# Window attention: reordering of the denominator write-back and the attention-output matmuls, and a second PSUM bank for the projection in the last block

A Trainium2 kernel in raw Bass, reviewed for correctness before it was run.

## The reference

~~~python
import numpy as np
import jax
import jax.numpy as jnp
def _softmax(x, axis=-1):
    return jax.nn.softmax(x, axis=axis)
def _gelu(x):
    return jax.nn.gelu(x, approximate=True)
def _silu(x):
    return jax.nn.silu(x)
def _sigmoid(x):
    return jax.nn.sigmoid(x)
def _layernorm(x, axis=-1, eps=1e-05):
    m = jnp.mean(x, axis=axis, keepdims=True)
    v = jnp.var(x, axis=axis, keepdims=True)
    return (x - m) / jnp.sqrt(v + eps)
def _scatter_add(tgt, idx, src, axis=0):
    return tgt.at[idx].add(src)
def _segment_sum(src, seg, n):
    return jax.ops.segment_sum(src, seg, n)
kernel_name = 'mk_conv_preact_d1_conv_nhwc384_r2_fe2ccc'
def setup_inputs(seed: int=0):
    np.random.seed(seed)
    _w = jnp.asarray
    def _rec_inputs():
        import jax
        import jax.numpy as jnp
        _gk = jax.random.key(seed)
        x = -0.0001204 + 0.9999 * jax.random.normal(jax.random.fold_in(_gk, 1), (8, 56, 88, 192), jnp.float32)
        return x
    x = _rec_inputs()
    def _L0_conv_setup():
        import jax, jax.numpy as jnp
        import numpy as np
        WH, WW = (7, 11)
        NUM_HEADS = 8
        key = jax.random.key(seed)
        ks = jax.random.split(key, 5)
        B, H, W, C = (8, 56, 88, 192)
        x = jax.random.normal(ks[0], (B, H, W, C), dtype=jnp.float32)
        s = 1.0 / np.sqrt(C)
        qkv_w = jax.random.normal(ks[1], (C, 3 * C), dtype=jnp.float32) * s
        qkv_b = jax.random.normal(ks[2], (3 * C,), dtype=jnp.float32) * 0.02
        proj_w = jax.random.normal(ks[3], (C, C), dtype=jnp.float32) * s
        proj_b = jax.random.normal(ks[4], (C,), dtype=jnp.float32) * 0.02
        return {'x': x, 'qkv_w': qkv_w, 'qkv_b': qkv_b, 'proj_w': proj_w, 'proj_b': proj_b}
    _L0_conv_all = _L0_conv_setup()
    _L0_conv_in = {k: v for k, v in _L0_conv_all.items() if k in ('qkv_w', 'qkv_b', 'proj_w', 'proj_b')}
    del _L0_conv_all
    return {'x': x, 'L0_conv_qkv_w': _L0_conv_in['qkv_w'], 'L0_conv_qkv_b': _L0_conv_in['qkv_b'], 'L0_conv_proj_w': _L0_conv_in['proj_w'], 'L0_conv_proj_b': _L0_conv_in['proj_b']}
def reference(x, L0_conv_qkv_w, L0_conv_qkv_b, L0_conv_proj_w, L0_conv_proj_b):
    import jax
    import jax.numpy as jnp
    def _L0_conv_ref(x, qkv_w, qkv_b, proj_w, proj_b):
        import jax, jax.numpy as jnp
        import numpy as np
        WH, WW = (7, 11)
        NUM_HEADS = 8
        B, H, W, C = x.shape
        Wh, Ww = (WH, WW)
        nh = NUM_HEADS
        hd = C // nh
        pad_h = (Wh - H % Wh) % Wh
        pad_w = (Ww - W % Ww) % Ww
        xp = jnp.pad(x, ((0, 0), (0, pad_h), (0, pad_w), (0, 0)))
        Hp, Wp = (xp.shape[1], xp.shape[2])
        nH, nW = (Hp // Wh, Wp // Ww)
        xw = xp.reshape(B, nH, Wh, nW, Ww, C).transpose(0, 1, 3, 2, 4, 5)
        Bnw = B * nH * nW
        N = Wh * Ww
        xw = xw.reshape(Bnw, N, C)
        qkv = xw @ qkv_w + qkv_b
        q, k, v = jnp.split(qkv, 3, axis=-1)
        q = q.reshape(Bnw, N, nh, hd).transpose(0, 2, 1, 3)
        k = k.reshape(Bnw, N, nh, hd).transpose(0, 2, 1, 3)
        v = v.reshape(Bnw, N, nh, hd).transpose(0, 2, 1, 3)
        attn = jnp.einsum('bhnd,bhmd->bhnm', q, k) / jnp.sqrt(jnp.float32(hd)).astype(q.dtype)
        attn = jax.nn.softmax(attn, axis=-1)
        out = jnp.einsum('bhnm,bhmd->bhnd', attn, v)
        out = out.transpose(0, 2, 1, 3).reshape(Bnw, N, C)
        out = out @ proj_w + proj_b
        out = out.reshape(B, nH, nW, Wh, Ww, C).transpose(0, 1, 3, 2, 4, 5).reshape(B, Hp, Wp, C)
        if pad_h or pad_w:
            out = out[:, :H, :W, :]
        return out
    def _gn(v, G=32, eps=1e-05):
        B_, H_, W_, C_ = v.shape
        g = v.reshape(B_, H_, W_, G, C_ // G)
        m = jnp.mean(g, axis=(1, 2, 4), keepdims=True)
        s = jnp.var(g, axis=(1, 2, 4), keepdims=True)
        return ((g - m) / jnp.sqrt(s + eps)).reshape(v.shape)
    def _ln_c(v, eps=1e-06):
        m = jnp.mean(v, axis=-1, keepdims=True)
        s = jnp.var(v, axis=-1, keepdims=True)
        return (v - m) / jnp.sqrt(s + eps)
    def _ln_t(v, eps=1e-05):
        m = jnp.mean(v, axis=-1, keepdims=True)
        s = jnp.var(v, axis=-1, keepdims=True)
        return (v - m) / jnp.sqrt(s + eps)
    def _to_tokens(v):
        B_, H_, W_, C_ = v.shape
        return v.reshape(B_, H_ * W_, C_)
    def _from_tokens(t, like):
        return t.reshape(like.shape)
    x = x + _L0_conv_ref(_gn(x), L0_conv_qkv_w, L0_conv_qkv_b, L0_conv_proj_w, L0_conv_proj_b)
    return x
_drawn_inputs = setup_inputs
def setup_inputs(seed=0):
    import zlib
    import numpy as np
    out = dict(_drawn_inputs(seed))
    spreads = {}
    factors = {'L0_conv_qkv_b': 2.72, 'L0_conv_proj_b': 2.989}
    for name, (base, spread) in spreads.items():
        noise = np.random.default_rng([zlib.crc32(name.encode()), seed]).standard_normal(out[name].shape)
        drawn = base * np.exp(spread * noise) if base else spread * noise
        out[name] = jnp.asarray(drawn.astype(out[name].dtype))
    for name, factor in factors.items():
        out[name] = (out[name] * factor).astype(out[name].dtype)
    return out
~~~

## The kernel before

This version passed the check below.

~~~python
import math
from contextlib import ExitStack
import concourse.bass as bass
from concourse import mybir
F32 = mybir.dt.float32
F16 = mybir.dt.float16
BF16 = mybir.dt.bfloat16
ALU = mybir.AluOpType
ACT = mybir.ActivationFunctionType
AXIS = mybir.AxisListType
RMAX = bass.bass_isa.ReduceOp.max
BATCH, HEIGHT, WIDTH, CH = 8, 56, 88, 192
WIN_H, WIN_W = 7, 11
TOK = WIN_H * WIN_W
TOKE = TOK + 1
HEADS, HD = 8, 24
GROUPS, GCH = 32, 6
EPS = 1e-5
NWC = WIDTH // WIN_W
STRIPS = 2
ROWS = STRIPS * WIN_H
PART = ROWS * NWC
BLOCKS = BATCH * HEIGHT // ROWS
BLOCKS_IMG = HEIGHT // ROWS
WINS = STRIPS * NWC
PAIRS = WINS // 2
N_PAIRS = BLOCKS * PAIRS
PAIRS_IMG = BLOCKS_IMG * PAIRS
TILES = WIN_W
COLS = WINS * TOK
CA, CB = 128, CH - 128
ROW_G, NG, NJ = 32, 4, 2
AUG = HD + 1
FULL = 128
PAD = FULL - TOK
NUM = 4 * TOK
HALF = 2 * WIN_W
N_PART = HALF * GCH // 2
SAMPLES = 4 * PART
DEN_P, DEN_F = 44, 28
STEP_TILES = [(0, 2), (2, 2), (4, 2), (6, 1), (7, 1), (8, 1), (9, 1), (10, 1)]
PIECES = [(0, 4), (4, 3), (7, 2), (9, 2)]
STAT_PIECES = [(0, 6), (6, 5)]
X_LEAD = PAIRS + 2
SPLIT_LEAD = X_LEAD + 1
NORM_LEAD = SPLIT_LEAD + 1
AV_LAG = 1
NUM_LAG = 2
INV_LAG = 4
BACK_LAG = 5
O_LAG = 8
P_LAG = PAIRS + O_LAG
FIRST, END = -NORM_LEAD, N_PAIRS + P_LAG
V_BUFS, NUM_BUFS, DEN_BUFS, INV_BUFS, ROW_BUFS = 4, 8, 4, 4, 8
AUG_ONE = 32768.0
MARGIN = 4.0
BIAS_ROOM = 64.0
LOG_SHIFT = math.log(64.0)
A_HI, B_HI2, A_LO, B_LO1 = range(4)
STAT = 512 - 4 * GROUPS
HI2, LO, ONE = CH, CH + CB, 2 * CH + CB
def exists(index, limit=N_PAIRS):
    return 0 <= index < limit
def stat_groups(slot):
    out = []
    for g in range(1, BATCH):
        base = g * PAIRS_IMG
        for h, first in ((0, base - 53), (1, base - 37)):
            for n in range(GROUPS):
                at = first + n // 2
                if at < FIRST:
                    at = FIRST + (2 * (at - first) + n % 2) // 4
                if at == slot:
                    out.append((g, h, n))
    return out
M1, DEV, SQ, DEV2, M2, ROOT, NEWTON, RSTD = 21, 20, 19, 18, 17, 16, 15, 14
def image_at(slot, lead):
    g, r = divmod(slot + lead, PAIRS_IMG)
    return g if r == 0 and 1 <= g < BATCH else None
def window_attention(nc, x, qkv_w, qkv_b, proj_w, proj_b, out):
    x_rows = x.rearrange("b (s r) (w c) d -> (b s) (r w) (c d)", r=ROWS, c=WIN_W)
    x_blk = x.rearrange("b (s r) (w c) d -> (b s) w r (c d)", r=ROWS, c=WIN_W)
    out_blk = out.rearrange("b (s r) (w c) d -> (b s) w r (c d)", r=ROWS, c=WIN_W)
    den_dram = nc.dram_tensor("den_dram", (ROW_BUFS, NG, NUM), F32, kind="Internal").ap()
    with ExitStack() as ctx:
        def sb(name, shape, dt=F32):
            return ctx.enter_context(nc.sbuf_tensor(name, shape, dt))
        def sem(name):
            return ctx.enter_context(nc.semaphore(name))
        ident = sb("ident", [128, 128])
        ident16 = sb("ident16", [128, 128], F16)
        ident_aug = sb("ident_aug", [TOK, TOK], BF16)
        ones = sb("ones", [128, 128])
        wA, wB, wB_lo = sb("wA", [CA, 3 * CH]), sb("wB", [128, 3 * CH]), sb("wB_lo", [128, 3 * CH])
        bias_in, bias_lo = sb("bias_in", [128, 3 * CH]), sb("bias_lo", [128, 3 * CH])
        p32 = sb("p32", [128, NJ, CH])
        W = ("hiA", "loA", "B", "Bb")
        wqk = {k: sb(f"wqk_{k}", [128, 4, NG, ROW_G], F16) for k in W}
        wv = {k: sb(f"wv_{k}", [128, CH], F16) for k in W}
        wp_hi, wp_lo = sb("wp_hi", [128, NJ, CH], F16), sb("wp_lo", [128, NJ, CH], F16)
        bp, bp_hi, bp_lo = sb("bp", [128, CH]), sb("bp_hi", [1, CH], F16), sb("bp_lo", [1, CH], F16)
        big_parts, big_own, big = sb("big_parts", [128, 4, 3]), sb("big_own", [128, 4]), sb("big", [128, 4])
        big_inv, bp_big, scale_inv = sb("big_inv", [128, 4]), sb("bp_big", [128, 1]), sb("scale_inv", [128, 1])
        exp_scale, out_scale, exp_shift = sb("exp_scale", [128, 1]), sb("out_scale", [128, 1]), sb("exp_shift", [128, 1])
        x_stat = [sb(f"x_stat{h}", [PART, HALF, CH]) for h in range(2)]
        stat6 = [sb(f"stat6_{p}", [PART, 2, GROUPS, 6]) for p in range(2)]
        mean_all, rstd_all = sb("mean_all", [PART, BATCH * GROUPS]), sb("rstd_all", [PART, BATCH * GROUPS])
        st_sum, st_var, half_power = sb("st_sum", [PART, GROUPS]), sb("st_var", [PART, GROUPS]), sb("half_power", [PART, GROUPS])
        st_root, newton = sb("st_root", [PART, GROUPS]), sb("newton", [PART, GROUPS])
        st_dev, st_sq = sb("st_dev", [PART, 2, GROUPS, 2]), sb("st_sq", [PART, 2, GROUPS, 2])
        x_norm = [sb(f"x_norm{p}", [PART, TILES, CH]) for p in range(2)]
        x_split = [sb(f"x_split{p}", [PART, TILES, 4 * CA], F16) for p in range(2)]
        y_blk = [sb(f"y_blk{p}", [PART, TILES, CH]) for p in range(2)]
        xT = [sb(f"xT{p}", [128, 4, COLS + PAD], F16) for p in range(2)]
        oT_hi = [sb(f"oT_hi{p}", [128, NJ, TILES, PART], F16) for p in range(2)]
        oT_lo = [sb(f"oT_lo{p}", [128, NJ, TILES, PART], F16) for p in range(2)]
        def sb_qk(name):
            return sb(name, [128, 4 * TOKE + PAD], F16)
        q_hi, q_lo = sb_qk("q_hi"), sb_qk("q_lo")
        k_hi = [sb_qk(f"k_hi{p}") for p in range(2)]
        k_lo = [sb_qk(f"k_lo{p}") for p in range(2)]
        v_all = [sb(f"v_all{p}", [TOK, 2 * HEADS, ROW_G]) for p in range(V_BUFS)]
        neg_max = sb("neg_max", [TOK, 4, NG, ROW_G], BF16)
        probs = [sb(f"probs{p}", [TOK, NG, 4 * TOK]) for p in range(2)]
        num = [sb(f"num{p}", [128, NUM]) for p in range(NUM_BUFS)]
        den = [sb(f"den{p}", [DEN_P, DEN_F]) for p in range(DEN_BUFS)]
        inv = [sb(f"inv{p}", [DEN_P, DEN_F]) for p in range(DEN_BUFS)]
        inv_all = [sb(f"inv_all{p}", [128, NUM]) for p in range(INV_BUFS)]
        o32 = [sb(f"o32_{p}", [128, NUM]) for p in range(2)]
        ps_s = ctx.enter_context(nc.psum_tensor("ps_s", [128, NG, 512], F32))
        ps_q = ctx.enter_context(nc.psum_tensor("ps_q", [128, 512], F32))
        ps_k = ctx.enter_context(nc.psum_tensor("ps_k", [128, 512], F32))
        ps_a = ctx.enter_context(nc.psum_tensor("ps_a", [128, 512], F32))
        ps_b = ctx.enter_context(nc.psum_tensor("ps_b", [128, 512], F32))
        ps_k16 = ps_k[:, :].bitcast(F16)
        pe_scores, pe_scoresT, pe_max = sem("pe_scores"), sem("pe_scoresT"), sem("pe_max_added")
        pe_q, pe_k, pe_v = sem("pe_q"), sem("pe_k"), sem("pe_v")
        pe_av, pe_proj, pe_xT = sem("pe_av"), sem("pe_proj"), sem("pe_xT")
        act_k, act_exp, act_xT, act_v = sem("act_k"), sem("act_exp"), sem("act_xT"), sem("act_v")
        act_num, act_oT, act_x = sem("act_num"), sem("act_oT"), sem("act_x")
        dve_max, dve_q_hi, dve_q, dve_k = sem("dve_max"), sem("dve_q_hi"), sem("dve_q"), sem("dve_k")
        dve_inv, dve_out = sem("dve_inv"), sem("dve_out")
        pool_o, pool_oT, pool_x = sem("pool_o"), sem("pool_oT"), sem("pool_x")
        dve_centred0, dve_norm0, pool_dup = sem("dve_centred0"), sem("dve_norm0"), sem("pool_dup")
        pool_centred, pool_norm = sem("pool_centred"), sem("pool_norm")
        dma_den = [sem(f"dma_den{p}") for p in range(DEN_BUFS)]
        dma_inv = [sem(f"dma_inv{p}") for p in range(DEN_BUFS)]
        dma_inv_all = [sem(f"dma_inv_all{p}") for p in range(INV_BUFS)]
        dma_x = [[sem(f"dma_x{p}_{k}") for k in range(len(PIECES))] for p in range(2)]
        dma_y = [[sem(f"dma_y{p}_{k}") for k in range(len(PIECES))] for p in range(2)]
        dma_out = [[sem(f"dma_out{p}_{k}") for k in range(len(PIECES))] for p in range(2)]
        dma_stat = [sem(f"dma_stat{p}") for p in range(2)]
        dma_w, dma_rows, dma_bias = sem("dma_w"), sem("dma_rows"), sem("dma_bias")
        pool_const, setup_w, weights_big = sem("pool_const"), sem("setup_w"), sem("weights_big")
        setup_chain, stat_read, stat_dev = sem("setup_chain"), sem("stat_read"), sem("stat_dev")
        pe_mean, pe_var, stat_var, pool_root = sem("pe_mean"), sem("pe_var"), sem("stat_var"), sem("pool_root")
        stats_done = sem("stats_done")
        def reach(eng, semaphore, count):
            if count > 0:
                eng.wait_ge(semaphore, count)
        def parity(s):
            return (s // PAIRS) % 2
        def piece(buf, k):
            t0, n = PIECES[k]
            return buf[:, t0:t0 + n, :].rearrange("p c d -> p (c d)")
        def piece_of(rows, c, k):
            t0, n = PIECES[k]
            return rows[c, :, :, t0 * CH:(t0 + n) * CH]
        def stat_landed(g):
            return 16 * (2 * min(g + 1, 2) + 4 * max(g - 1, 0))
        def x_step(bufs, s):
            t0, n = STEP_TILES[s % PAIRS]
            return bufs[parity(s)][:, t0:t0 + n, :]
        def xT_tokens(buf, c):
            return xT[buf][:, :, 0:COLS].rearrange("p k (v c r) -> p k v c r", v=WINS, c=WIN_W)[:, :, :, c, :]
        def xT_psum(c):
            at = 4 * c * PART
            return ps_k16[:, at:at + 4 * PART].rearrange("p (k v r) -> p k v r", k=4, v=WINS)
        def oT_tokens(t, s):
            at = (s % PAIRS) * 2 * WIN_H
            return t[parity(s)][:, :, :, at:at + 2 * WIN_H].rearrange("p j c t -> p (j c) t")
        def by_column(t):
            return t[:, 0:NUM].rearrange("p (a t) -> p a t", t=2 * WIN_H)
        def scores():
            return ps_s[0:TOK, :, 0:4 * TOKE].rearrange("p g (a n) -> p g a n", a=4)[:, :, :, 0:TOK]
        def heads(t):
            return t[:, 0:4 * TOKE].rearrange("p (a n) -> p a n", a=4)[:, :, 0:TOK]
        def of_image(table, g):
            return table[:, g * GROUPS:(g + 1) * GROUPS]
        block = ctx.enter_context(nc.Block())
        @block.sync
        def _(sp):
            sp.wait_ge(pool_const, 3)
            p_rows = proj_w.rearrange("(j g d) c -> g d j c", g=NG, d=HD)
            for g in range(NG):
                sp.dma_start(p32[ROW_G * g:ROW_G * g + HD, :, :], p_rows[g, :, :, :]).then_inc(dma_rows, 16)
            b_row = qkv_b.rearrange("(a c) -> a c", a=1)
            for row in (CB, CB + ROW_G):
                sp.dma_start(bias_in[row:row + 1, :], b_row).then_inc(dma_rows, 16)
            sp.wait_ge(setup_w, 1)
            sp.dma_start(wp_hi[HD:HD + 1, 0, :], bp_hi[:, :]).then_inc(dma_bias, 16)
            sp.dma_start(wp_hi[ROW_G + HD:ROW_G + HD + 1, 0, :], bp_lo[:, :]).then_inc(dma_bias, 16)
            for i in range(FIRST, END):
                p = i - NUM_LAG
                if exists(p):
                    sp.wait_ge(act_num, p + 1)
                    reach(sp, dve_inv, p - DEN_BUFS + 1)
                    sp.dma_start(den[p % DEN_BUFS][:, :], num[p % NUM_BUFS][HD:128:ROW_G, :]).then_inc(dma_den[p % DEN_BUFS], 16)
                b = i - BACK_LAG
                if exists(b):
                    sp.wait_ge(dma_inv[b % DEN_BUFS], 16 * (b // DEN_BUFS + 1))
                    reach(sp, pool_o, b - INV_BUFS + 1)
                    for g in range(NG):
                        sp.dma_start(inv_all[b % INV_BUFS][ROW_G * g:ROW_G * (g + 1), :],
                                     den_dram[b % ROW_BUFS, g:g + 1, :].broadcast_to([ROW_G, NUM]))\
                            .then_inc(dma_inv_all[b % INV_BUFS], 16)
                d = i - INV_LAG
                if exists(d):
                    sp.wait_ge(dve_inv, d + 1)
                    reach(sp, pool_o, d - ROW_BUFS + 1)
                    sp.dma_start(den_dram[d % ROW_BUFS, :, :].rearrange("g (a e) -> (g a) e", e=DEN_F), inv[d % DEN_BUFS][:, :])\
                        .then_inc(dma_inv[d % DEN_BUFS], 16)
                c, r = divmod(i - 5, PAIRS)
                if r % 2 == 0 and 0 <= c < BLOCKS:
                    k = r // 2
                    reach(sp, dma_out[c % 2][k], 16 * (c // 2))
                    sp.dma_start(piece(y_blk[c % 2], k), piece_of(x_blk, c, k)).then_inc(dma_y[c % 2][k], 16)
                for h in range(2):
                    g, r = divmod(i + 67 - 16 * h, PAIRS_IMG)
                    if r % 3 == 0 and r <= 9 and 2 <= g < BATCH:
                        n, k = divmod(r // 3, 2)
                        t0, tiles = STAT_PIECES[k]
                        sp.wait_ge(stat_read, 2 * g + h - 1)
                        sp.dma_start(x_stat[h][:, n * TILES + t0:n * TILES + t0 + tiles, :].rearrange("p c d -> p (c d)"),
                                     x_rows[g * BLOCKS_IMG + 2 * h + n, :, t0 * CH:(t0 + tiles) * CH]).then_inc(dma_stat[h], 16)
            for p in range(2):
                for k in range(len(PIECES)):
                    sp.wait_ge(dma_out[p][k], 16 * (BLOCKS // 2))
        @block.gpsimd
        def _(pool):
            nc.gpsimd.memset(p32[:, :, :], 0.0).then_inc(pool_const, 1)
            nc.gpsimd.memset(bias_in[:, :], 0.0).then_inc(pool_const, 1)
            nc.gpsimd.memset(ident[:, :], 0.0).then_inc(pool_const, 1)
            nc.gpsimd.memset(ones[:, :], 1.0).then_inc(pool_const, 1)
            nc.gpsimd.memset(half_power[:, :], -0.5).then_inc(pool_const, 1)
            pool.wait_ge(pool_const, 5)
            nc.gpsimd.affine_select(out=ident[:, :], in_=ident[:, :], compare_op=ALU.not_equal, fill=1.0,
                                    base=0, pattern=[[-1, 128]], channel_multiplier=1).then_inc(pool_const, 1)
            for p in range(2):
                nc.gpsimd.memset(x_split[p][:, :, ONE:], 1.0)
            pool.wait_ge(weights_big, 1)
            nc.gpsimd.partition_all_reduce(big[:, :], big_own[:, :], 128, RMAX).then_inc(weights_big, 1)
            def root(g):
                pool.wait_ge(stat_var, g + 1)
                nc.gpsimd.tensor_tensor(st_root[:, :], st_var[:, :], half_power[:, :], ALU.pow).then_inc(pool_root, 1)
            root(0)
            def of_group(table, g, n):
                return of_image(table, g).unsqueeze(1).unsqueeze(3).broadcast_to([PART, n, GROUPS, GCH])
            for i in range(FIRST, END):
                o = i - O_LAG
                if exists(o):
                    pool.wait_ge(dma_inv_all[o % INV_BUFS], NG * 16 * (o // INV_BUFS + 1))
                    nc.gpsimd.tensor_tensor(o32[o % 2][:, :], num[o % NUM_BUFS][:, :], inv_all[o % INV_BUFS][:, :], ALU.mult)\
                        .then_inc(pool_o, 1)
                n = i + NORM_LEAD
                if exists(n) and n >= PAIRS:
                    g = n // PAIRS_IMG
                    if n % PAIRS_IMG == 0 or n == PAIRS:
                        pool.wait_ge(stats_done, g + 1)
                    if n % 2 == 0:
                        pool.wait_ge(dma_x[parity(n)][n % PAIRS // 2], 16 * (n // PAIRS // 2 + 1))
                    tiles = STEP_TILES[n % PAIRS][1]
                    x4 = x_step(x_norm, n).rearrange("p c (g k) -> p c g k", k=GCH)
                    nc.gpsimd.tensor_tensor(x4, x4, of_group(mean_all, g, tiles), ALU.subtract).then_inc(pool_centred, 1)
                    pool.wait_ge(pool_centred, n - PAIRS + 1)
                    nc.gpsimd.tensor_tensor(x4, x4, of_group(rstd_all, g, tiles), ALU.mult).then_inc(pool_norm, 1)
                x_s = i + SPLIT_LEAD
                if exists(x_s):
                    pool.wait_ge(act_x, x_s + 1)
                    xs = x_step(x_split, x_s)
                    nc.gpsimd.tensor_copy(xs[:, :, HI2:LO], xs[:, :, CA:CH])
                    nc.gpsimd.tensor_tensor(xs[:, :, LO:ONE], x_step(x_norm, x_s), xs[:, :, 0:CH], ALU.subtract)\
                        .then_inc(pool_x, 1)
                if exists(o):
                    pool.wait_ge(act_oT, o + 1)
                    nc.gpsimd.tensor_tensor(oT_tokens(oT_lo, o), by_column(o32[o % 2]), oT_tokens(oT_hi, o),
                                            ALU.subtract).then_inc(pool_oT, 1)
                g = image_at(i, ROOT)
                if g is not None:
                    root(g)
        @block.scalar
        def _(act):
            nc.scalar.dma_start(wA[:, :], qkv_w[0:CA, :]).then_inc(dma_w, 16)
            nc.scalar.dma_start(wB[0:CB, :], qkv_w[CA:CH, :]).then_inc(dma_w, 16)
            nc.scalar.dma_start(wB[CB:128, :], qkv_w[CA:CH, :]).then_inc(dma_w, 16)
            nc.scalar.dma_start(bp[:, :], proj_b.rearrange("(a c) -> a c", a=1).broadcast_to([128, CH])).then_inc(dma_w, 16)
            def load_half(g, h):
                reach(act, stat_read, 2 * g + h - 1)
                for n in range(2):
                    nc.scalar.dma_start(x_stat[h][:, n * TILES:(n + 1) * TILES, :].rearrange("p c d -> p (c d)"),
                                        x_rows[g * BLOCKS_IMG + 2 * h + n, :, :], max_dma_last_dim=2112)\
                        .then_inc(dma_stat[h], 16)
            def load_x(c, k):
                reach(act, pool_x, PAIRS * (c - 2) + 2 * k + 2)
                nc.scalar.dma_start(piece(x_norm[c % 2], k), piece_of(x_blk, c, k)).then_inc(dma_x[c % 2][k], 16)
            def store_y(c, k):
                act.wait_ge(dve_out, PAIRS * c + 2 * k + 2)
                nc.scalar.dma_start(piece_of(out_blk, c, k), piece(y_blk[c % 2], k)).then_inc(dma_out[c % 2][k], 16)
            for h in range(2):
                load_half(0, h)
            for c in range(2):
                for k in range(len(PIECES)):
                    load_x(c, k)
            load_half(1, 0)
            load_half(1, 1)
            for i in range(FIRST, END):
                p = i - NUM_LAG
                if exists(p):
                    act.wait_ge(pe_av, p + 1)
                    reach(act, pool_o, p - NUM_BUFS + 1)
                    nc.scalar.activation(num[p % NUM_BUFS][:, :], ps_a[:, 0:NUM], ACT.Copy).then_inc(act_num, 1)
                x_s = i - 1 + X_LEAD
                if exists(x_s):
                    act.wait_ge(pe_xT, x_s + 1)
                    t0, n = STEP_TILES[x_s % PAIRS]
                    for c in range(n):
                        last = nc.scalar.activation(xT_tokens(parity(x_s), t0 + c), xT_psum(c), ACT.Copy)
                    last.then_inc(act_xT, 1)
                x_s = i + SPLIT_LEAD
                if exists(x_s):
                    if x_s < PAIRS:
                        act.wait_ge(dve_norm0, 1)
                    else:
                        act.wait_ge(pool_norm, x_s - PAIRS + 1)
                    nc.scalar.activation(x_step(x_split, x_s)[:, :, 0:CH], x_step(x_norm, x_s), ACT.Copy)\
                        .then_inc(act_x, 1)
                v = i + 1
                if exists(v):
                    act.wait_ge(pe_v, v + 1)
                    nc.scalar.activation(v_all[v % V_BUFS][:, :, 0:HD],
                                         ps_a[0:TOK, 0:2 * CH].rearrange("p (h d) -> p h d", d=HD), ACT.Copy)\
                        .then_inc(act_v, 1)
                k = i + 1
                if exists(k):
                    act.wait_ge(pe_k, k + 1)
                    nc.scalar.activation(heads(k_hi[k % 2]), heads(ps_k), ACT.Copy).then_inc(act_k, 1)
                o = i - O_LAG
                if exists(o):
                    act.wait_ge(pool_o, o + 1)
                    reach(act, pe_proj, o // PAIRS * PAIRS - PAIRS)
                    nc.scalar.activation(oT_tokens(oT_hi, o), by_column(o32[o % 2]), ACT.Copy).then_inc(act_oT, 1)
                if exists(i):
                    act.wait_ge(pe_scoresT, i + 1)
                    reach(act, pe_av, i - 1)
                    nc.scalar.activation(probs[i % 2][:, :, :].rearrange("p g (a n) -> p g a n", a=4), scores(),
                                         ACT.Exp, bias=exp_shift[0:TOK, :], scale=exp_scale[0:TOK, :])\
                        .then_inc(act_exp, 1)
                c, r = divmod(i + 18, PAIRS)
                if r % 2 == 0 and 2 <= c < BLOCKS:
                    load_x(c, r // 2)
                c, r = divmod(i - P_LAG - 2, PAIRS)
                if r % 2 == 0 and 0 <= c < BLOCKS:
                    store_y(c, r // 2)
            store_y(BLOCKS - 1, 3)
        @block.vector
        def _(dve):
            chained = [0]
            def link(instruction):
                chained[0] += 1
                instruction.then_inc(setup_chain, 1)
                dve.wait_ge(setup_chain, chained[0])
            tt, ts, copy = nc.vector.tensor_tensor, nc.vector.tensor_scalar, nc.vector.tensor_copy
            memset = nc.vector.memset
            def group_stats(g, h, n):
                if n == 0:
                    dve.wait_ge(dma_stat[h], stat_landed(g))
                last = nc.vector.bn_stats(stat6[g % 2][:, h, n, :], x_stat[h][:, :, GCH * n:GCH * (n + 1)])
                if n == GROUPS - 1:
                    last.then_inc(stat_read, 1)
            def parts(g):
                return stat6[g % 2][:, :, :, :].rearrange("p h g (e t) -> p h g e t", e=2)
            def mean(g):
                dve.wait_ge(pe_mean, g + 1)
                sums = ps_q[0:PART, STAT:STAT + 4 * GROUPS].rearrange("p (h g e) -> p g h e", h=2, e=2)
                link(nc.vector.tensor_reduce(st_sum[:, :], sums, AXIS.XY, ALU.add))
                link(ts(of_image(mean_all, g), st_sum[:, :], 1.0 / SAMPLES, None, ALU.mult))
            def deviations(g):
                for h in range(2):
                    last = tt(st_dev[:, h, :, :], parts(g)[:, h, :, :, 1],
                              of_image(mean_all, g).unsqueeze(2).broadcast_to([PART, GROUPS, 2]), ALU.subtract)
                link(last)
            def square(g):
                link(tt(st_sq[:, :, :, :], st_dev[:, :, :, :], st_dev[:, :, :, :], ALU.mult))
            def second_moments(g):
                for h in range(2):
                    last = nc.vector.scalar_tensor_tensor(out=st_dev[:, h, :, :], in0=st_sq[:, h, :, :], scalar=float(N_PART),
                                                          in1=parts(g)[:, h, :, :, 2], op0=ALU.mult, op1=ALU.add)
                last.then_inc(stat_dev, 1)
            def variance(g):
                dve.wait_ge(pe_var, g + 1)
                sums = ps_q[0:PART, STAT:STAT + 4 * GROUPS].rearrange("p (h g e) -> p g h e", h=2, e=2)
                link(nc.vector.tensor_reduce(st_sum[:, :], sums, AXIS.XY, ALU.add))
                ts(st_var[:, :], st_sum[:, :], 1.0 / (SAMPLES * N_PART), EPS, ALU.mult, ALU.add).then_inc(stat_var, 1)
            def newton_step(g):
                dve.wait_ge(pool_root, g + 1)
                dve.wait_ge(stat_var, g + 1)
                link(tt(newton[:, :], st_root[:, :], st_root[:, :], ALU.mult))
                link(tt(newton[:, :], newton[:, :], st_var[:, :], ALU.mult))
            def newton_root(g):
                link(ts(newton[:, :], newton[:, :], -0.5, 1.5, ALU.mult, ALU.add))
                tt(of_image(rstd_all, g), st_root[:, :], newton[:, :], ALU.mult).then_inc(stats_done, 1)
            memset(exp_shift[:, :], LOG_SHIFT)
            memset(neg_max[:, :, :, :], 0.0)
            for p in range(V_BUFS):
                memset(v_all[p][:, :, HD + 1:], 0.0)
                memset(v_all[p][:, :, HD:HD + 1], 1.0)
            for k in W:
                memset(wqk[k][:, :, :, :], 0.0)
            for t in (q_hi, q_lo, *k_hi, *k_lo):
                memset(t[:, :], 0.0)
            for p in range(2):
                memset(xT[p][:, :, COLS:], 0.0)
            link(memset(big_parts[:, :, :], 0.0))
            def magnitude(kind, n, t):
                return nc.vector.tensor_reduce(big_parts[:, kind, n:n + 1], t, AXIS.X, ALU.max, apply_absolute_value=True)
            dve.wait_ge(dma_w, 4 * 16)
            dve.wait_ge(dma_rows, 6 * 16)
            for kind in range(3):
                cols = slice(kind * CH, (kind + 1) * CH)
                magnitude(kind, 0, wA[:, cols])
                magnitude(kind, 1, wB[:, cols])
                last = magnitude(kind, 2, bias_in[:, cols])
            magnitude(3, 0, p32[:, :, :].rearrange("p j c -> p (j c)"))
            last = nc.vector.tensor_reduce(bp_big[:, :], bp[:, :], AXIS.X, ALU.max, apply_absolute_value=True)
            link(last)
            link(ts(big_parts[:, 0:3, 2:3], big_parts[:, 0:3, 2:3], 1.0 / BIAS_ROOM, None, ALU.mult))
            link(nc.vector.tensor_reduce(big_own[:, :], big_parts[:, :, :], AXIS.X, ALU.max))
            link(ts(big_own[:, :], big_own[:, :], 1e-30, None, ALU.max))
            ts(big_own[:, 0:2], big_own[:, 0:2], MARGIN, None, ALU.mult).then_inc(weights_big, 1)
            for h in range(2):
                for n in range(GROUPS):
                    group_stats(0, h, n)
            mean(0)
            deviations(0)
            square(0)
            second_moments(0)
            variance(0)
            newton_step(0)
            newton_root(0)
            for k in range(len(PIECES)):
                dve.wait_ge(dma_x[0][k], 16)
            dve.wait_ge(stats_done, 1)
            x4 = x_norm[0][:, :, :].rearrange("p c (g k) -> p c g k", k=GCH)
            def of_group(table):
                return of_image(table, 0).unsqueeze(1).unsqueeze(3).broadcast_to([PART, TILES, GROUPS, GCH])
            tt(x4, x4, of_group(mean_all), ALU.subtract).then_inc(dve_centred0, 1)
            dve.wait_ge(dve_centred0, 1)
            tt(x4, x4, of_group(rstd_all), ALU.mult).then_inc(dve_norm0, 1)
            dve.wait_ge(weights_big, 2)
            link(nc.vector.reciprocal(scale_inv[:, :], big[:, 2:3]))
            link(ts(bp_big[:, :], bp_big[:, :], 1.0 / BIAS_ROOM, None, ALU.mult))
            link(tt(bp_big[:, :], bp_big[:, :], scale_inv[:, :], ALU.mult))
            link(tt(big[:, 3:4], big[:, 3:4], bp_big[:, :], ALU.max))
            link(tt(out_scale[:, :], big[:, 2:3], big[:, 3:4], ALU.mult))
            link(nc.vector.reciprocal(scale_inv[:, :], out_scale[:, :]))
            link(ts(bp[:, :], bp[:, :], scale_inv[:, :], None, ALU.mult))
            link(copy(bp_hi[:, :], bp[0:1, :]))
            link(tt(bp_lo[:, :], bp[0:1, :], bp_hi[:, :], ALU.subtract))
            link(nc.vector.reciprocal(big_inv[:, :], big[:, :]))
            link(tt(exp_scale[:, :], big[:, 0:1], big[:, 1:2], ALU.mult))
            link(ts(exp_scale[:, :], exp_scale[:, :], float(HD) ** -0.5, None, ALU.mult))
            for kind in range(3):
                cols = slice(kind * CH, (kind + 1) * CH)
                for w in (wA, wB, bias_in):
                    last = ts(w[:, cols], w[:, cols], big_inv[:, kind:kind + 1], None, ALU.mult)
            link(ts(p32[:, :, :], p32[:, :, :], big_inv[:, 3:4], None, ALU.mult))
            def spread(t, rows=slice(0, 128)):
                return t[rows, :, :, :].rearrange("p a g e -> p (a g) e")[:, :, 0:HD]
            def by_head(w, rows=slice(0, 128)):
                return w[rows, 0:2 * CH].rearrange("p (h d) -> p h d", d=HD)
            top, low, r64, r96 = slice(0, CB), slice(CB, 128), slice(CB, CB + ROW_G), slice(CB + ROW_G, 128)
            v = slice(2 * CH, 3 * CH)
            copy(spread(wqk["hiA"]), by_head(wA))
            copy(wv["hiA"][:, :], wA[:, v])
            copy(spread(wqk["Bb"]), by_head(wB))
            copy(wv["Bb"][:, :], wB[:, v])
            copy(wp_hi[:, :, :], p32[:, :, :])
            copy(spread(wqk["B"], top), by_head(wB, top))
            link(copy(wv["B"][top, :], wB[top, v]))
            tt(spread(wqk["loA"]), by_head(wA), spread(wqk["hiA"]), ALU.subtract)
            tt(wv["loA"][:, :], wA[:, v], wv["hiA"][:, :], ALU.subtract)
            tt(wp_lo[:, :, :], p32[:, :, :], wp_hi[:, :, :], ALU.subtract).then_inc(setup_w, 1)
            tt(spread(wqk["B"], low), by_head(wB, low), spread(wqk["Bb"], low), ALU.subtract)
            link(tt(wv["B"][low, :], wB[low, v], wv["Bb"][low, :], ALU.subtract))
            copy(spread(wqk["Bb"], low), by_head(bias_in, low))
            link(copy(wv["Bb"][low, :], bias_in[low, v]))
            tt(bias_lo[r96, 0:2 * CH].rearrange("p (h d) -> p h d", d=HD), by_head(bias_in, r96), spread(wqk["Bb"], r96), ALU.subtract)
            link(tt(bias_lo[r96, v], bias_in[r96, v], wv["Bb"][r96, :], ALU.subtract))
            copy(spread(wqk["Bb"], r96), by_head(bias_lo, r96))
            copy(wv["Bb"][r96, :], bias_lo[r96, v])
            link(memset(wqk["Bb"][CB:CB + 1, 2:4, :, HD:HD + 1], AUG_ONE))
            dve.wait_ge(pool_const, 6)
            copy(ident16[:, :], ident[:, :])
            ts(ident_aug[:, :], ident[0:TOK, 0:TOK], 1.0 / AUG_ONE, None, ALU.mult).then_inc(setup_w, 1)
            for i in range(FIRST, END):
                if exists(i):
                    dve.wait_ge(pe_scores, i + 1)
                    nc.vector.tensor_reduce(neg_max[:, :, :, HD:HD + 1].rearrange("p a g e -> p g (a e)"),
                                            scores(), AXIS.X, ALU.max, negate=True).then_inc(dve_max, 1)
                r = i - P_LAG
                if exists(r):
                    dve.wait_ge(pe_proj, r + 1)
                    if r % 2 == 0:
                        dve.wait_ge(dma_y[parity(r)][r % PAIRS // 2], 16 * (r // PAIRS // 2 + 1))
                    y = x_step(y_blk, r)
                    nc.vector.scalar_tensor_tensor(
                        out=y, in0=ps_b[0:PART, 0:STEP_TILES[r % PAIRS][1] * CH].rearrange("p (c d) -> p c d", d=CH),
                        scalar=out_scale[0:PART, :], in1=y, op0=ALU.mult, op1=ALU.add).then_inc(dve_out, 1)
                if exists(i):
                    dve.wait_ge(pe_max, i + 1)
                    tt(heads(q_lo), heads(ps_q), heads(q_hi), ALU.subtract).then_inc(dve_q, 1)
                k = i + 1
                if exists(k):
                    dve.wait_ge(act_k, k + 1)
                    tt(heads(k_lo[k % 2]), heads(ps_k), heads(k_hi[k % 2]), ALU.subtract).then_inc(dve_k, 1)
                d = i - INV_LAG
                if exists(d):
                    dve.wait_ge(dma_den[d % DEN_BUFS], 16 * (d // DEN_BUFS + 1))
                    reach(dve, dma_inv[d % DEN_BUFS], 16 * (d // DEN_BUFS))
                    nc.vector.reciprocal(inv[d % DEN_BUFS][:, :], den[d % DEN_BUFS][:, :]).then_inc(dve_inv, 1)
                for job in stat_groups(i):
                    group_stats(*job)
                q = i + 1
                if exists(q):
                    dve.wait_ge(pe_q, q + 1)
                    copy(heads(q_hi), heads(ps_q)).then_inc(dve_q_hi, 1)
                if image_at(i, M1) is not None:
                    mean(image_at(i, M1))
                if image_at(i, DEV) is not None:
                    deviations(image_at(i, DEV))
                if image_at(i, SQ) is not None:
                    square(image_at(i, SQ))
                if image_at(i, DEV2) is not None:
                    second_moments(image_at(i, DEV2))
                if image_at(i, M2) is not None:
                    variance(image_at(i, M2))
                if image_at(i, NEWTON) is not None:
                    newton_step(image_at(i, NEWTON))
                if image_at(i, RSTD) is not None:
                    newton_root(image_at(i, RSTD))
        @block.tensor
        def _(pe):
            mm = nc.tensor.matmul
            def means(g, begins=False):
                pe.wait_ge(stat_read, 2 * g + 2)
                rhs = stat6[g % 2][:, :, :, :].rearrange("p h g (e t) -> p (h g e) t", e=2)[:, :, 1]
                mm(ps_q[0:PART, STAT:STAT + 4 * GROUPS], ones[0:PART, 0:PART], rhs, start=begins, stop=True, skip_group_check=True).then_inc(pe_mean, 1)
            def squares(g, begins=False):
                pe.wait_ge(stat_dev, g + 1)
                mm(ps_q[0:PART, STAT:STAT + 4 * GROUPS], ones[0:PART, 0:PART], st_dev[:, :, :, :].rearrange("p h g e -> p (h g e)"),
                   start=begins, stop=True, skip_group_check=True).then_inc(pe_var, 1)
            pe.wait_ge(pool_const, 6)
            means(0, True)
            squares(0, True)
            pe.wait_ge(setup_w, 2)
            pe.wait_ge(dma_bias, 2 * 16)
            reach(pe, stat_var, 1)
            def products(dst, pairs, first=True):
                for n, (lhsT, rhs) in enumerate(pairs):
                    last = mm(dst, lhsT, rhs, start=first and n == 0, stop=n == len(pairs) - 1, skip_group_check=True)
                return last
            PASSES = ((A_HI, "hiA"), (A_HI, "loA"), (A_LO, "hiA"), (B_HI2, "B"), (B_LO1, "Bb"))
            def qk_projection(bank, which, j, s):
                at = 2 * (s % PAIRS) * TOK
                dst = bank[:, 2 * j * TOKE:2 * (j + 1) * TOKE].rearrange("p (w n) -> p w n", w=2)[:, :, 0:TOK]
                return products(dst, [(wqk[w][:, 2 * which + j, :, :].rearrange("p g e -> p (g e)"),
                                       xT[parity(s)][:, c, at:at + 2 * TOK]) for c, w in PASSES], first=j == 0)
            def v_projection(s):
                for w in range(2):
                    at = (2 * (s % PAIRS) + w) * TOK
                    last = products(ps_a[:, w * CH:(w + 1) * CH],
                                    [(xT[parity(s)][:, c, at:at + FULL], wv[k][:, :]) for c, k in PASSES], first=w == 0)
                return last
            def project(r, c):
                t0 = STEP_TILES[r % PAIRS][0]
                hi, lo = oT_hi[parity(r)], oT_lo[parity(r)]
                passes = []
                for j in range(NJ):
                    passes += [(hi[:, j, t0 + c, :], wp_hi[:, j, :]), (hi[:, j, t0 + c, :], wp_lo[:, j, :]),
                               (lo[:, j, t0 + c, :], wp_hi[:, j, :])]
                return products(ps_b[0:PART, c * CH:(c + 1) * CH], passes, first=c == 0)
            def attention_output(s, w):
                for j in range(NJ):
                    for g in range(NG):
                        at = (2 * w + j) * TOK
                        o = ps_a[ROW_G * g:ROW_G * (g + 1), 2 * j * TOK:2 * (j + 1) * TOK]\
                            .rearrange("p (c w r) -> p c w r", c=WIN_W, w=2)[:, :, w, :]
                        last = mm(o, v_all[s % V_BUFS][:, HEADS * w + NG * j + g, :], probs[s % 2][:, g, at:at + TOK],
                                  start=True, stop=True, skip_group_check=True)
                return last
            def rows(g):
                return slice(ROW_G * g, ROW_G * g + AUG)
            def transposed_scores(s, pairs, begins):
                for k, q in pairs:
                    for w in range(2):
                        for j in range(NJ):
                            a, at = (2 * j + w) * TOKE, (2 * w + j) * TOKE
                            for g in range(NG):
                                last = mm(ps_s[:, g, at:at + TOK], k[rows(g), a:a + FULL], q[rows(g), a:a + TOK],
                                          start=begins, stop=False, skip_group_check=True)
                            begins = False
                return last
            for i in range(FIRST, END):
                if exists(i):
                    pe.wait_ge(dve_q_hi, i + 1)
                    pe.wait_ge(act_k, i + 1)
                    reach(pe, act_exp, i)
                    for w in range(2):
                        for j in range(NJ):
                            a, at = (2 * j + w) * TOKE, (2 * w + j) * TOKE
                            for g in range(NG):
                                last = mm(ps_s[:, g, at:at + TOK], q_hi[rows(g), a:a + FULL],
                                          k_hi[i % 2][rows(g), a:a + TOK], start=w == 0 and j == 0, stop=True,
                                          skip_group_check=True)
                    last.then_inc(pe_scores, 1)
                r = i - P_LAG
                if exists(r):
                    reach(pe, dve_out, r)
                    if r % PAIRS == 0:
                        pe.wait_ge(pool_oT, r + PAIRS)
                    for c in range(STEP_TILES[r % PAIRS][1]):
                        last = project(r, c)
                    last.then_inc(pe_proj, 1)
                v = i + 1
                if exists(v):
                    reach(pe, act_xT, min(v // PAIRS * PAIRS + PAIRS, N_PAIRS))
                    reach(pe, act_num, i - NUM_LAG + 1)
                    reach(pe, act_v, v)
                    v_projection(v).then_inc(pe_v, 1)
                k = i + 1
                if exists(k):
                    pe.wait_ge(act_xT, min(i + X_LEAD, N_PAIRS))
                    reach(pe, dve_k, k)
                    qk_projection(ps_k, 1, 0, k)
                    qk_projection(ps_k, 1, 1, k).then_inc(pe_k, 1)
                if exists(i):
                    pe.wait_ge(dve_max, i + 1)
                    for w in range(2):
                        for j in range(NJ):
                            at = (2 * j + w) * TOKE
                            last = mm(ps_q[:, at:at + TOK], neg_max[:, 2 * w + j, :, :].rearrange("p g e -> p (g e)"),
                                      ident_aug[:, :], start=False, stop=True, skip_group_check=True)
                    last.then_inc(pe_max, 1)
                    pe.wait_ge(dve_k, i + 1)
                    transposed_scores(i, ((k_hi[i % 2], q_hi), (k_lo[i % 2], q_hi)), True)
                if exists(i):
                    pe.wait_ge(dve_q, i + 1)
                    transposed_scores(i, ((k_hi[i % 2], q_lo),), False).then_inc(pe_scoresT, 1)
                q = i + 1
                if exists(q):
                    reach(pe, dve_q, q)
                    qk_projection(ps_q, 0, 0, q)
                    if image_at(i, M1) is not None:
                        means(image_at(i, M1))
                    if image_at(i, M2) is not None:
                        squares(image_at(i, M2))
                    qk_projection(ps_q, 0, 1, q).then_inc(pe_q, 1)
                a = i - AV_LAG
                if exists(a):
                    pe.wait_ge(act_exp, a + 1)
                    pe.wait_ge(act_v, min(i + 2, N_PAIRS))
                    reach(pe, act_num, a)
                    attention_output(a, 0)
                    attention_output(a, 1).then_inc(pe_av, 1)
                x_s = i + X_LEAD
                if exists(x_s):
                    reach(pe, dve_k, i + 2)
                    reach(pe, act_xT, x_s)
                    pe.wait_ge(pool_x, x_s + 1)
                    t0, n = STEP_TILES[x_s % PAIRS]
                    for c in range(n):
                        for chunk in range(4):
                            at = (4 * c + chunk) * PART
                            last = nc.tensor.transpose(ps_k16[:, at:at + PART],
                                                       x_split[parity(x_s)][:, t0 + c, chunk * CA:(chunk + 1) * CA],
                                                       ident16[0:PART, 0:PART])
                    last.then_inc(pe_xT, 1)
def kernel(x, L0_conv_qkv_w, L0_conv_qkv_b, L0_conv_proj_w, L0_conv_proj_b):
    import numpy as np
    import concourse.bacc as bacc
    from concourse.bass_utils import run_bass_kernel_spmd
    nc = bacc.Bacc("TRN2", target_bir_lowering=False, num_devices=1)
    given = {"x": x, "qkv_w": L0_conv_qkv_w, "qkv_b": L0_conv_qkv_b, "proj_w": L0_conv_proj_w, "proj_b": L0_conv_proj_b}
    arrays = {f"in_{name}": np.ascontiguousarray(a) for name, a in given.items()}
    args = [nc.dram_tensor(name, a.shape, mybir.dt.from_np(a.dtype), kind="ExternalInput").ap()
            for name, a in arrays.items()]
    out = nc.dram_tensor("out", (BATCH, HEIGHT, WIDTH, CH), F32, kind="ExternalOutput").ap()
    window_attention(nc, *args, out)
    result = run_bass_kernel_spmd(nc, [arrays], core_ids=[0])
    return result.results[0]["out"]
~~~

## The change

The change shortens the latency-bound parts of the pipeline. On the sync engine the reciprocal of pair i−4 goes to DRAM before the broadcast of pair i−5, so the write starts earlier. On the tensor engine the transposes of coming input run before the attention output, which has to wait for the exponentials. Once the last query has been consumed, the projections of the last block alternate between ps_b and the free ps_q, so a projection can run while VectorE adds the previous one to the output.

~~~diff
--- before.py
+++ after.py
@@ -178,8 +178,10 @@
             return ps_k16[:, at:at + 4 * PART].rearrange("p (k v r) -> p k v r", k=4, v=WINS)
         def oT_tokens(t, s):
             at = (s % PAIRS) * 2 * WIN_H
             return t[parity(s)][:, :, :, at:at + 2 * WIN_H].rearrange("p j c t -> p (j c) t")
+        def y_bank(r):
+            return ps_q if r >= N_PAIRS - PAIRS and r % 2 else ps_b
         def by_column(t):
             return t[:, 0:NUM].rearrange("p (a t) -> p a t", t=2 * WIN_H)
         def scores():
             return ps_s[0:TOK, :, 0:4 * TOKE].rearrange("p g (a n) -> p g a n", a=4)[:, :, :, 0:TOK]
@@ -205,22 +207,22 @@
                 if exists(p):
                     sp.wait_ge(act_num, p + 1)
                     reach(sp, dve_inv, p - DEN_BUFS + 1)
                     sp.dma_start(den[p % DEN_BUFS][:, :], num[p % NUM_BUFS][HD:128:ROW_G, :]).then_inc(dma_den[p % DEN_BUFS], 16)
+                d = i - INV_LAG
+                if exists(d):
+                    sp.wait_ge(dve_inv, d + 1)
+                    reach(sp, pool_o, d - ROW_BUFS + 1)
+                    sp.dma_start(den_dram[d % ROW_BUFS, :, :].rearrange("g (a e) -> (g a) e", e=DEN_F), inv[d % DEN_BUFS][:, :])\
+                        .then_inc(dma_inv[d % DEN_BUFS], 16)
                 b = i - BACK_LAG
                 if exists(b):
                     sp.wait_ge(dma_inv[b % DEN_BUFS], 16 * (b // DEN_BUFS + 1))
                     reach(sp, pool_o, b - INV_BUFS + 1)
                     for g in range(NG):
                         sp.dma_start(inv_all[b % INV_BUFS][ROW_G * g:ROW_G * (g + 1), :],
                                      den_dram[b % ROW_BUFS, g:g + 1, :].broadcast_to([ROW_G, NUM]))\
                             .then_inc(dma_inv_all[b % INV_BUFS], 16)
-                d = i - INV_LAG
-                if exists(d):
-                    sp.wait_ge(dve_inv, d + 1)
-                    reach(sp, pool_o, d - ROW_BUFS + 1)
-                    sp.dma_start(den_dram[d % ROW_BUFS, :, :].rearrange("g (a e) -> (g a) e", e=DEN_F), inv[d % DEN_BUFS][:, :])\
-                        .then_inc(dma_inv[d % DEN_BUFS], 16)
                 c, r = divmod(i - 5, PAIRS)
                 if r % 2 == 0 and 0 <= c < BLOCKS:
                     k = r // 2
                     reach(sp, dma_out[c % 2][k], 16 * (c // 2))
@@ -513,9 +515,9 @@
                     if r % 2 == 0:
                         dve.wait_ge(dma_y[parity(r)][r % PAIRS // 2], 16 * (r // PAIRS // 2 + 1))
                     y = x_step(y_blk, r)
                     nc.vector.scalar_tensor_tensor(
-                        out=y, in0=ps_b[0:PART, 0:STEP_TILES[r % PAIRS][1] * CH].rearrange("p (c d) -> p c d", d=CH),
+                        out=y, in0=y_bank(r)[0:PART, 0:STEP_TILES[r % PAIRS][1] * CH].rearrange("p (c d) -> p c d", d=CH),
                         scalar=out_scale[0:PART, :], in1=y, op0=ALU.mult, op1=ALU.add).then_inc(dve_out, 1)
                 if exists(i):
                     dve.wait_ge(pe_max, i + 1)
                     tt(heads(q_lo), heads(ps_q), heads(q_hi), ALU.subtract).then_inc(dve_q, 1)
@@ -580,16 +582,16 @@
                     at = (2 * (s % PAIRS) + w) * TOK
                     last = products(ps_a[:, w * CH:(w + 1) * CH],
                                     [(xT[parity(s)][:, c, at:at + FULL], wv[k][:, :]) for c, k in PASSES], first=w == 0)
                 return last
-            def project(r, c):
+            def project(bank, r, c):
                 t0 = STEP_TILES[r % PAIRS][0]
                 hi, lo = oT_hi[parity(r)], oT_lo[parity(r)]
                 passes = []
                 for j in range(NJ):
                     passes += [(hi[:, j, t0 + c, :], wp_hi[:, j, :]), (hi[:, j, t0 + c, :], wp_lo[:, j, :]),
                                (lo[:, j, t0 + c, :], wp_hi[:, j, :])]
-                return products(ps_b[0:PART, c * CH:(c + 1) * CH], passes, first=c == 0)
+                return products(bank[0:PART, c * CH:(c + 1) * CH], passes, first=c == 0)
             def attention_output(s, w):
                 for j in range(NJ):
                     for g in range(NG):
                         at = (2 * w + j) * TOK
@@ -624,13 +626,15 @@
                                           skip_group_check=True)
                     last.then_inc(pe_scores, 1)
                 r = i - P_LAG
                 if exists(r):
-                    reach(pe, dve_out, r)
+                    reach(pe, dve_out, r if r < N_PAIRS - PAIRS else r - 1)
+                    if r == N_PAIRS - PAIRS + 1:
+                        pe.wait_ge(dve_q, N_PAIRS)
                     if r % PAIRS == 0:
                         pe.wait_ge(pool_oT, r + PAIRS)
                     for c in range(STEP_TILES[r % PAIRS][1]):
-                        last = project(r, c)
+                        last = project(y_bank(r), r, c)
                     last.then_inc(pe_proj, 1)
                 v = i + 1
                 if exists(v):
                     reach(pe, act_xT, min(v // PAIRS * PAIRS + PAIRS, N_PAIRS))
@@ -664,15 +668,8 @@
                         means(image_at(i, M1))
                     if image_at(i, M2) is not None:
                         squares(image_at(i, M2))
                     qk_projection(ps_q, 0, 1, q).then_inc(pe_q, 1)
-                a = i - AV_LAG
-                if exists(a):
-                    pe.wait_ge(act_exp, a + 1)
-                    pe.wait_ge(act_v, min(i + 2, N_PAIRS))
-                    reach(pe, act_num, a)
-                    attention_output(a, 0)
-                    attention_output(a, 1).then_inc(pe_av, 1)
                 x_s = i + X_LEAD
                 if exists(x_s):
                     reach(pe, dve_k, i + 2)
                     reach(pe, act_xT, x_s)
@@ -684,8 +681,15 @@
                             last = nc.tensor.transpose(ps_k16[:, at:at + PART],
                                                        x_split[parity(x_s)][:, t0 + c, chunk * CA:(chunk + 1) * CA],
                                                        ident16[0:PART, 0:PART])
                     last.then_inc(pe_xT, 1)
+                a = i - AV_LAG
+                if exists(a):
+                    pe.wait_ge(act_exp, a + 1)
+                    pe.wait_ge(act_v, min(i + 2, N_PAIRS))
+                    reach(pe, act_num, a)
+                    attention_output(a, 0)
+                    attention_output(a, 1).then_inc(pe_av, 1)
 def kernel(x, L0_conv_qkv_w, L0_conv_qkv_b, L0_conv_proj_w, L0_conv_proj_b):
     import numpy as np
     import concourse.bacc as bacc
     from concourse.bass_utils import run_bass_kernel_spmd
~~~

## The check

The check is the build for the chip, then a run in the instruction-level simulator with its race detector on. The run must end, and the outputs must be finite and agree with the reference within bounds. The ways it can end:

A. it passes
B. a data race: two accesses to the same memory (SBUF, PSUM or DRAM) that nothing orders, a PSUM bank conflict among them
C. a semaphore race: a wait that different increments can meet, or an increment or clear that is not ordered with a wait and can change what the wait sees
D. deadlock or hang: instructions wait on each other for ever, whether the build finds the cycle, the simulator stops, or the run times out
E. NaN or inf turns up in an output or on the way
F. wrong values: finite, but they differ from the reference by more than the check allows
G. a read of memory that was never written or still holds another tile's data, or an access out of bounds
H. the build refuses the kernel: no space, an operand or instruction that the hardware rules do not allow, or a check of the builder such as low-precision accumulation
I. the chip stops the program with an error

## The review, before the run

Constants: PAIRS=8, N_PAIRS=256, X_LEAD=10, P_LAG=16, O_LAG=8, END=272. The last block is r=248..255.

**Sync-engine reorder: safe.** In trip i the write d=i−4 waits for dve_inv ≥ i−3, which VectorE reaches in its trip i. The broadcast b=i−5 then waits for dma_inv[b%4], whose DMA was issued a trip earlier. b and d never share a slot modulo 4, and the next increment of that semaphore (d=b+4) is issued three trips later. Reuse of den_dram is still held by `reach(sp, pool_o, d - ROW_BUFS + 1)`.

No cycle appears. GpSimd trip i needs the broadcast of i−8 from SP trip i−3, hence VectorE trip i−3.

**Transposes before attention output: safe.** The transposes in PE trip i wait for:
- dve_k ≥ i+2, reached in VectorE trip i;
- act_xT ≥ i+10, reached in ScalarE trip i, which needs pe_av ≥ i−1 and pe_xT ≥ i+10 from PE trip i−1;
- pool_x ≥ i+11, reached in GpSimd trip i−1.

None needs the attention output of trip i. For ps_a, `v_projection` still waits for act_num ≥ i−1, and attention output for act_v ≥ min(i+2, 256) and act_num ≥ a. Reuse of probs is guarded by `reach(act, pe_av, i - 1)`, which covers v_all too.

**ps_q as output bank: safe.** Odd r from 249 use it. `if r == N_PAIRS - PAIRS + 1: pe.wait_ge(dve_q, N_PAIRS)` fires at r=249, after the last q_lo read. The last statistics use of the bank is around trip 206. Two tiles fill columns 0:384, below STAT=384. The first matmul has start set and the second tile overwrites cleared columns.

**dve_out wait at the start of the last block: not safe.** `y_bank` gives:
- r=247: ps_b (247 < 248)
- r=248: ps_b (even)
- r=249: ps_q
- r=250: ps_b

The wait is `reach(pe, dve_out, r if r < N_PAIRS - PAIRS else r - 1)`. Looking back two projections is right only if the preceding one used the other bank. For r=250 the wait is 249, so r=248 has been read. For r=251 it is 250, so r=249 has been read. For r=249 the bank is new.

For r=248 the wait is 247, so only r=0..246 are known to be read. VectorE may still be reading r=247 from ps_b[0:112, 0:192] while PE starts r=248 into ps_b[0:112, 0:384].

Other orderings could close the gap:
- PE trip 263, after r=247, has no more waits. i, v, k, q, a and x_s are all out of range.
- At r=248, `pe.wait_ge(pool_oT, r + PAIRS)` asks for 256, thus GpSimd o=255 in trip 263.
- That needs the broadcast of pair 255 from SP trip 260, hence dve_inv 256 from VectorE trip 259, which follows only the output of r=243.
- It also needs act_oT 256 from ScalarE trip 263. The latest earlier store_y is in trip 262 and waits for dve_out ≥ 246. The store waiting for 248 is in trip 264, after that act_oT.

No path therefore reaches the r=247 read, which is in VectorE trip 263. The old wait, dve_out ≥ 248, did order it. The DMA round trips before pool_oT 256 probably let the read finish in time, so the values may be right. A detector that follows semaphores should still report the pair. The Trainium skill's page "PSUM — Partial Sum Buffer" also makes a TensorE write beside a VectorE read of one bank and quadrant a collision.

**Rest.** Shapes, dtypes and arithmetic are unchanged, and each r still increments pe_proj and dve_out once. oT reuse is still guarded by pe_proj.

The least trusted place is the wait at r=248: it needs 248 and gets 247.

Chances: A 0.09, B 0.84, C 0.01, D 0.02, E 0.005, F 0.02, G 0.005, H 0.005, I 0.005.

Forecast: B

## The result

The version failed with a data race.

~~~text
PsumBankConflict: PSUM bank conflict (core 0): PE WRITE(ps_b) and the earlier DVE READ(ps_b) both use PSUM bank 7, partitions 0-31, and nothing orders them: the earlier instruction is DVE instruction #2227 and engine PE is only synchronized with DVE instructions through #2226. Two engines may not access one 2048-byte PSUM bank within the same 32-partition quadrant at the same time, reads included and whether or not their bytes overlap (here partitions 0-111 on DVE and 0-111 on PE): the bank is one single-ported RAM per partition and the hardware does not arbitrate. On trn2 the NEFF runs to completion and NRT reports TRAINIUM_NC_ERROR_TYPE_PSUM_COLLISION (NRT_EXEC_COMPLETED_WITH_ERR, code 1004), a colliding read can return corrupted data and a colliding Activation or DVE write is mostly dropped; measured for every pairing of a PE write, an Activation read or write and a DVE read or write in one block, clean across quadrants and across banks. Order the two with a semaphore wait, or put them on different banks. (neuron-cc's scheduler fences such pairs, in a pass concourse does not run; Tile serializes the accesses to each PSUM bank.)
Prior Instruction I-15388 : DVE TensorScalarPtr wait:S[pe_proj]>=248 out=[dt.float32@y_blk0_set+1920:[[2112, 112], [1, 192]]] in=[dt.float32@ps_b_set:[[512, 112], [1, 192]], dt.float32@out_scale_set:[[1, 112], [1, 1]], dt.float32@y_blk0_set+1920:[[2112, 112], [1, 192]]] op0=AluOpType.mult reverse0=False op1=AluOpType.add reverse1=False apply_transpose=False is_tensor_scalar_addr=False is_scalar_tensor_tensor=True is_tensor_tensor_scan=False negate_second_output=False  update:S[dve_out]++1
Current Instruction I-52955 :  PE Matmult wait:S[pool_oT]>=256 out=[dt.float32@ps_b_set:[[512, 112], [1, 192]]] in=[dt.float16@wp_hi_set:[[384, 128], [1, 192]], dt.float16@oT_hi1_set:[[2464, 128], [1, 112]]] start_tensor_calc=True stop_tensor_calc=False tile_size=(128, 128) tile_position=(0, 0) 
~~~

## The repair

A later version passed the same check. Against the failing version:

~~~diff
--- before.py
+++ after.py
@@ -627,7 +627,7 @@
                     last.then_inc(pe_scores, 1)
                 r = i - P_LAG
                 if exists(r):
-                    reach(pe, dve_out, r if r < N_PAIRS - PAIRS else r - 1)
+                    reach(pe, dve_out, r if r <= N_PAIRS - PAIRS else r - 1)
                     if r == N_PAIRS - PAIRS + 1:
                         pe.wait_ge(dve_q, N_PAIRS)
                     if r % PAIRS == 0:
~~~

## Why

**The fault.** The change gives the last block two output banks through `return ps_q if r >= N_PAIRS - PAIRS and r % 2 else ps_b`. It also relaxes the wait that guards reuse of the bank:

`reach(pe, dve_out, r if r < N_PAIRS - PAIRS else r - 1)`

Both expressions switch at r = 248. The bank rule concerns the bank that projection r writes. The relaxed wait needs the previous projection to have written the other bank, which first holds one trip later, at r = 249.

The four projections around the switch are:

| r | bank | bank of r−1 | wait given | wait needed |
|---|---|---|---|---|
| 247 | ps_b | ps_b | 247 | 247 |
| 248 | ps_b | ps_b | 247 | 248 |
| 249 | ps_q | ps_b | 248 | none for ps_q from dve_out |
| 250 | ps_b | ps_q | 249 | 249 |

VectorE adds one to dve_out per projection it has read, so r = 247 counts as read only at 248. The wait at r = 248 asks for 247, which TensorE already demanded before r = 247. It adds no ordering at all.

**The tool's message.** The earlier instruction waits for `S[pe_proj]>=248` and writes `y_blk0_set+1920`. The first value is r + 1 for r = 247. The second is tile 10 of 192 channels in the even buffer, which is step 7 of block 30, again r = 247.

The current instruction is the matmul with `wait:S[pool_oT]>=256`, the value of `pe.wait_ge(pool_oT, r + PAIRS)` at r = 248. It reads `oT_hi1_set`, the odd parity of block 31, and it has start set. It is therefore the first matmul of r = 248.

Its output is columns 0 to 191 of ps_b on 112 partitions, exactly what the VectorE instruction reads. The conflict thus covers the same bytes as well as the same bank. VectorE trips 262 and 263 hold one add each, for r = 246 and r = 247. This fits PE being "only synchronized with DVE instructions through #2226", one short of the reader #2227.

The wait on pool_oT does not close the gap. It reaches back through GpSimd's work on pair 255, the broadcast and the reciprocal of that pair in VectorE trip 259. None of these follows the add of r = 247. ScalarE's store that waits for 248 comes in trip 264, after the act_oT that GpSimd needs.

**The repair.** One comparison changes: `r if r <= N_PAIRS - PAIRS else r - 1`. At r = 248 the wait becomes 248, so the add of r = 247 has finished before ps_b is written. From r = 249 on, the relaxed value is right because the banks alternate. At r = 250, for example, 249 means that r = 248 has left ps_b.

This cures the fault, because it restores the missing order between the reader and the next writer. The overlap inside the last block remains.

Nothing else differs between the failing and the passing version. The sync-engine reorder, the move of the transposes before the attention output, the borrowing of ps_q with its `pe.wait_ge(dve_q, N_PAIRS)` and the new `project(bank, r, c)` all stay, so they did not cause this failure.

**Not settled.** The report shows missing order. It does not show whether the two accesses overlapped in simulated time, or what values the failing version would have produced.

## On a chip

It could do harm, if the two accesses met in time. The Trainium skill's page "PSUM — Partial Sum Buffer" says a TensorE write and a VectorE read in one bank and quadrant are not arbitrated, that the run completes with status 1004, and that the reader mostly gets wrong data; even without a same-cycle collision, r = 248 would overwrite any columns that r = 247's add had not yet read. How often they would meet on a chip is not shown.

## The review in hindsight

The review found the fault and chose the right letter. The deciding step was to list the banks for r = 247 to 250 and set each wait beside the read it must cover: "For r=248 the wait is 247, so only r=0..246 are known to be read." It then followed the pool_oT wait through GpSimd, SP, VectorE and ScalarE and showed that no indirect path orders the read. This matters because such a path would have made the short wait harmless.

It could have added that the value 247 was already required before r = 247, so the wait at r = 248 did nothing.

Two small points remain. The last statistics use of ps_q is in trip 207 (224 − 17), not "around trip 206"; this does not affect the conclusion, since the dve_q wait comes far later. The remark that DMA round trips "probably let the read finish in time" is a guess that no run or message shown here tests.

## What to carry to other kernels

When a single buffer becomes a pair of alternating ones partway through a loop, write out the buffer and the wait for the last trip of the old scheme and the first few of the new. A wait that looks back two uses can by itself cover reuse only where the previous use went to the other buffer; here the first trip of the new scheme still used the old buffer, so the wait could not relax until one trip later. Check the added buffer's own earlier users as well. When a short wait stands beside others, follow those back to the actual reader before counting on them for order.
